# A change to a kernel

A Trainium2 kernel in raw Bass for eight cores. Each change is traced through the code before it is run; then its result is given, and at the end why.

## The inputs

The reference program's inputs, by name, type and shape, before any split over the cores:

~~~text
L0_attn_x: float32 [8, 2048, 1024]
L0_attn_time_decay: float32 [64]
L0_attn_time_first: float32 [64]
L0_attn_key_w: float32 [64, 1024]
L0_attn_value_w: float32 [64, 1024]
L0_attn_output_w: float32 [1024, 64]
L0_attn_time_shift_gates: float32 [1024]
L0_attn_ln_w: float32 [1024]
L0_attn_ln_b: float32 [1024]
L0_ffn_W1: float32 [4096, 1024]
L0_ffn_b1: float32 [4096]
L0_ffn_W2: float32 [1024, 4096]
L0_ffn_b2: float32 [1024]
L1_attn_W_x: float32 [2048, 1024]
L1_attn_b_x: float32 [2048]
L1_attn_W_dt: float32 [1024, 1024]
L1_attn_b_dt: float32 [1024]
L1_attn_A_log: float32 [1024]
L1_ffn_weight: float32 [1024, 1024]
~~~

## The kernel

This version passes the check below. Parts that the changes do not touch are left out, as marked.

~~~python
import contextlib
import numpy as np
import ml_dtypes
import concourse.bass as bass
import concourse.mybir as mybir
from concourse.bass_utils import run_bass_kernel_spmd
F32 = mybir.dt.float32
BF16 = mybir.dt.bfloat16
FP8 = mybir.dt.float8e4
I32 = mybir.dt.int32
Alu = mybir.AluOpType
Act = mybir.ActivationFunctionType
# ... lines 13 to 20 left out
B, S, D, N, FF = 8, 2048, 1024, 64, 4096
DC = D // 128
J = FF // 128
G = 4
GW = S // G
TT = GW // 128
class Chain:
    def __init__(self, sem):
        self.sem, self.n = sem, 0
    def __call__(self, ins):
        ins.then_inc(self.sem, 1)
        self.n += 1
        return self.n
def build_core():
# ... lines 35 to 39 left out
    x_in = I("x", [S, D])
    xT = I("xT", [D, S])
    w1p = I("w1p", [128, J * 1024])
    w2p = I("w2p", [128, J * 1024])
    l1p = I("l1p", [128, 32 * 1024])
    kvt = I("kvt", [128, 2 * DC * N])
    owt = I("owt", [N, D])
# ... lines 47 to 52 left out
    outs["outT"] = nc.dram_tensor("outT", [D, S], F32, kind="ExternalOutput").ap()
    outT = outs["outT"]
    with contextlib.ExitStack() as EX:
        E = EX.enter_context
        fence = E(nc.sbuf_tensor("fence", [128, 212800], mybir.dt.uint8))
        BASE = 16512
        ZU = 1024
        XB = ZU + 32 * 4096
        Y = XB + 4 * 8192
        YT = Y + 8192
        YX = YT + 9 * 2048
        CB = YX + 3 * 2048 + 2 * 2048 + 2048 + 4096 + 2048
        HOLE = ZU + 31 * 4096 + 3072
        def at(name, off, shape, dt):
            return nc.alloc_sbuf_tensor_at(name, shape, dt, offset=BASE + off)
        w1all = at("w1f", ZU, [128, J * 1024], F32)
        w1f = [w1all[:, 1024 * p:1024 * (p + 1)] for p in range(J)]
        w1q = [at("w1q%d" % p, ZU + 4096 * p - 1024, [128, 1024], FP8) for p in range(J)]
        hq = [at("hq%d" % p, ZU + 4096 * p, [128, GW], BF16) for p in range(J)]
# ... lines 72 to 79 stand in the diff
        x1n = (at("x1n0", YT, [128, D], F32), at("x1n1", YT + 4 * 2048, [128, D], F32))
        xn1t = at("xn1tok", YT + 2 * 2048, [128, D], BF16)
        qt = at("qtok", YT + 3 * 2048, [128, D], BF16)
        xr = [at("xring%d" % k, YX + 2048 * k, [128, GW], F32) for k in range(3)]
        sg = [at("sgate%d" % k, YX + 3 * 2048 + 2048 * k, [128, GW], F32) for k in range(2)]
# ... lines 85 to 91 stand in the diff
        xtok = [at("xtok%d" % k, YX + 2048 * k, [128, D], BF16) for k in range(2)]
        xs = [at("xs%d" % k, YX + 4096 + 1024 * k, [128, GW], BF16) for k in range(2)]
        mixt = [at("mixt%d" % k, YX + 6144 + 2048 * k, [128, GW], F32) for k in range(2)]
        sqx = [at("sqx%d" % k, YX + 10240 + 1024 * k, [128, GW], BF16) for k in range(2)]
        kvs = at("kvs", YX + 12288, [128, 2 * DC * N], F32)
        AT = {n: at("at_" + n, YT + 2048 * i, [N, GW], F32) for i, n in
              enumerate(("msq", "rs", "kr", "vr", "kv", "st"))}
        o = CB
        identb = at("identb", o, [128, 128], BF16)
# ... lines 101 to 106 left out
        absc = at("absc", o + 2176, [128, 80], F32)
        bst = at("bst", o + 2496, [128, 48], F32)
        mv = at("mv", o + 2688, [128, 8], F32)
        rs4 = at("rs4", o + 2720, [128, 8], F32)
# ... lines 111 to 114 left out
        b2v, b1v = vp[:, 32:40], vp[:, 40:72]
        tdv, tfv = vp[0:N, 72:73], vp[0:N, 73:74]
        bdt, bx = vp[:, 74:82], vp[:, 82:98]
        gsig, gsig1m, aneg, atmp = sm[:, 0:8], sm[:, 8:16], sm[:, 16:24], sm[:, 24:32]
# ... lines 119 to 126 left out
        ps = E(nc.psum_tensor("ps", [128, 4096], F32))
        def bank(b):
            return ps[:, 512 * b:512 * (b + 1)]
        def pair(b):
            return ps[:, 512 * b:512 * (b + 2)]
# ... lines 132 to 146 stand in the diff
        s_sum, s_scm, s_scd = sem("wsum"), sem("scale_mm"), sem("scale_ready")
        s_tw1, s_td1, s_tw, s_td = sem("w1_int"), sem("w1_tern"), sem("w_int"), sem("w_tern")
        s_f1, s_gelu, s_f2, s_silu = sem("ffn1_mm"), sem("gelu"), sem("ffn2_mm"), sem("ep_silu")
        s_o, s_t, s_x1, s_cast = sem("o_mm"), sem("ep_mul"), sem("ep_add"), sem("x1_bf")
        s_t1s, s_bn2, s_rs2, s_nm2 = sem("ln2_tr_stat"), sem("ln2_stat"), sem("ln2_rstd"), sem("ln2_nmr")
        s_t1, s_n1, s_n2, s_amx = sem("ln2_tr"), sem("ln2_norm"), sem("ln2_norm_bf"), sem("ln2_amax")
        s_q1, s_q2, s_dg, s_rho = sem("q_round"), sem("q_bf"), sem("rho_diag"), sem("rho_mm")
        s_t2, s_t3, s_e2, s_e3, s_rrow = sem("xn1_tr"), sem("q_tr"), sem("xn1_evac"), sem("q_evac"), sem("rho_row")
        s_l1 = sem("l1_mm")
        s_z, s_bt, s_ct, s_E, s_dA = sem("z_out"), sem("b_out"), sem("c_out"), sem("e_held"), sem("dta")
        s_cc = sem("c_min")
        s_ez, s_ln, s_alp, s_tanh, s_gate = sem("exp_z"), sem("dt_made"), sem("alpha"), sem("tanh_c"), sem("gate")
        s_v, s_h, s_abv, s_abh, s_y = sem("v_made"), sem("h_scan"), sem("abs_v"), sem("abs_h"), sem("y_made")
        s_c = sem("dve_chain")
# ... lines 161 to 171 stand in the diff
            c, w = b // 4, b % 4
            return 48 + (c, 8 + c, 16 + c, 24 + c)[w]
        def act_abs(i):
# ... lines 175 to 202 stand in the diff
                        e.wait_ge(s_td, q - 32 + 1)
                    elif q < 96:
                        if act_abs(q - 64):
                            e.wait_ge(s_absa, n_abs(q - 64, True))
# ... lines 207 to 209 left out
                        e.wait_ge(s_td, q - 64 + 1)
                i = r % 32
                src = (w2p if r < 64 else l1p)[:, i * 1024:(i + 1) * 1024]
                e.dma_start(out=stg[k][:], in_=src).then_inc(s_S[k], 16)
# ... lines 214 to 219 stand in the diff
                    m = e.matmul(ps[0:N, 128 + h:129 + h], kvs[:, h * 512 + c * N:h * 512 + (c + 1) * N], lnb[:, c:c + 1],
                                 start=(c == 0), stop=(c == DC - 1))
            m.then_inc(s_su, 1)
            e.wait_ge(s_d0, 1)
            for h in range(2):
                for c in range(DC):
# ... lines 226 to 246 stand in the diff
                    st, sp = c == 0, c == DC - 1
                    n = a * DC + c
                    e.wait_ge(s_xs, n + 1)
                    e.matmul(bank(kb)[0:N, :], kvp[:, c * N:(c + 1) * N], xs[n % 2][:], start=st, stop=sp)
                    e.matmul(bank(kb + 1)[0:N, :], kvp[:, 512 + c * N:512 + (c + 1) * N], xs[n % 2][:], start=st, stop=sp)
                    e.matmul(bank(kb + 2)[0:N, :], oned[:], xs[n % 2][:], start=st, stop=sp)
                    e.matmul(bank(kb + 3)[0:N, :], oned[:], sqx[n % 2][:], start=st, stop=sp)._wait_ge(s_sq, n + 1).then_inc(s_kvm, 1)
            def scale(b, n, k):
                e.matmul(ps[:, 512 * b:512 * b + 1], onesf[:], wsum[n], start=True, stop=True)._wait_ge(s_sum, k + 1).then_inc(s_scm, 1)
            scale(3, "w1", 0)
            def ffn1(g, p):
# ... lines 258 to 265 left out
                m.then_inc(s_f1, 1)
            def ffn2(g, c):
                b = 4 + c % 2
                if c >= 2:
                    e.wait_ge(s_silu, g * DC + c - 1)
                else:
                    e.wait_ge(s_gelu, (g + 1) * J)
                for j in range(J):
                    m = e.matmul(bank(b), w2q[j][:, c * 128:(c + 1) * 128], hq[j][:], start=(j == 0), stop=(j == J - 1))
                m.then_inc(s_f2, 1)
            def omm(g, c, b):
                i = g * DC + c
                e.wait_ge(s_silu, i + 1)
                if c >= 2 and g:
                    e.wait_ge(s_t, i - 1)
                e.matmul(bank(b), owb[:, c * 128:(c + 1) * 128], states[:, g * GW:(g + 1) * GW], start=True, stop=True).then_inc(s_o, 1)
# ... lines 282 to 299 left out
            def tr_stat(g, tt):
# ... lines 301 to 303 left out
                if tt == 0:
                    e.wait_ge(s_cast, (g + 1) * DC)
                    e.wait_ge(s_t, (g + 1) * DC)
# ... lines 307 to 319 left out
            def tr_back(g, tt, q):
                if q:
                    e.wait_ge(s_e2, 4 * g + tt + 1)
                elif tt:
                    e.wait_ge(s_e3, 4 * g + tt)
                src = qt if q else xn1t
                e.wait_ge(s_q2 if q else s_n2, 4 * g + tt + 1)
                for c in range(DC):
                    m = e.matmul(ps[:, 3072 + 128 * c:3072 + 128 * (c + 1)], src[:, c * 128:(c + 1) * 128], identb[:],
                                 start=True, stop=True)
                m.then_inc(s_t3 if q else s_t2, 1)
                if q:
                    e.matmul(ps[:, 1536 + 128 * tt:1536 + 128 * (tt + 1)], onesf[:], diag[:], start=True, stop=True)._wait_ge(
                        s_dg, 4 * g + tt + 1).then_inc(s_rho, 1)
            def ln2_at(g, p):
                if 4 <= p < 8:
# ... lines 336 to 345 stand in the diff
            scale(3, "w2", 1)
            e.wait_ge(s_scd, 2)
            for j in range(J):
                e.wait_ge(s_td, j + 1)
                if j == 0:
                    e.wait_ge(s_gelu, J)
                for c in range(DC):
                    m = e.matmul(bank(c), w2q[j][:, c * 128:(c + 1) * 128], hq[j][:], start=(j == 0), stop=(j == J - 1))
                    if j == J - 1:
# ... lines 355 to 361 stand in the diff
                    ln2_at(g - 1, p)
                    if g == 1 and p < 3:
                        e.wait_ge(s_t, p + 1)
                    if g == 3 and p == 0:
                        e.wait_ge(s_xback, 16)
# ... lines 367 to 372 stand in the diff
                        scale(4, WN[k], k)
                        e.wait_ge(s_scd, k + 1)
                e.wait_ge(s_e3, 4 * g)
                e.wait_ge(s_rrow, g)
                e.wait_ge(s_gelu, (g + 1) * J)
                for c in range(DC):
                    if c >= 2:
                        omm(g, c - 2, 6 + c % 2)
# ... lines 381 to 383 left out
                omm(g, 7, 7)
            for p in range(J):
                ln2_at(G - 1, p)
            e.wait_ge(s_e3, 4 * G)
            e.wait_ge(s_rrow, G)
            for c in range(DC):
                l1(G - 1, c)
        @blk.vector
        def _(e):
            e.memset(c_eps, 1e-5)
# ... lines 394 to 399 stand in the diff
            n = dv(e.tensor_scalar(netf, etf, -1.0, None, Alu.mult)._wait_ge(s_a0, 6))
            e.tensor_copy(bvv, ps[0:N, 129:130])._wait_ge(s_su, 1)
            e.wait_ge(s_c, n)
            e.tensor_mul(ekb, netf, ps[0:N, 128:129])
            for c in range(DC):
                for h in range(2):
                    m = e.tensor_scalar(kvs[:, h * 512 + c * N:h * 512 + (c + 1) * N], kvs[:, h * 512 + c * N:h * 512 + (c + 1) * N],
                                        lnw[:, c:c + 1], None, Alu.mult)
            m.then_inc(s_d0, 1)
            e.tensor_copy(owb[:], owf[:])._wait_ge(s_owin, 16).then_inc(s_ow, 1)
            e.wait_ge(s_su, 2)
            e.wait_ge(s_d0, 1)
            for c in range(DC):
                for h in range(2):
# ... lines 414 to 456 stand in the diff
                    s_mt, n + 1).then_inc(s_xs, 1)
            def post(a, st):
                kb = 4 * (a % 2)
                if st == 0:
# ... lines 461 to 463 left out
                    e.tensor_sub(AT["rs"][:], bank(kb + 3)[0:N, :], AT["msq"][:])._wait_ge(s_am, 4 * a + 1).then_inc(s_dp, 1)
                elif st == 1:
                    if a:
                        e.wait_ge(s_dp, 4 * a - 1)
                    e.tensor_mul(AT["kr"][:], bank(kb)[0:N, :], AT["rs"][:])._wait_ge(s_am, 4 * a + 3).then_inc(s_dp, 1)
                    n = dv(e.tensor_mul(AT["vr"][:], bank(kb + 1)[0:N, :], AT["rs"][:]))
                    return n
                elif st == 2:
                    e.wait_ge(s_c, dv.n)
                    e.scalar_tensor_tensor(AT["kv"][:], AT["vr"][:], bvv, AT["kr"][:], Alu.add, Alu.mult)._wait_ge(
                        s_am, 4 * a + 4).then_inc(s_dp, 1)
                    if a:
                        e.wait_ge(s_stb, a)
                        n = dv(e.tensor_copy(stc, AT["st"][:, GW - 1:GW]))
# ... lines 478 to 488 stand in the diff
            def scale(n, k, src, numel, eps, op1):
                m = dv(e.tensor_reduce(wsum[n], src, AxX, Alu.add))
                e.wait_ge(s_c, m)
                e.nop().then_inc(s_sum, 1)
                return lambda b: scale2(n, k, b, numel, eps, op1)
            def scale2(n, k, b, numel, eps, op1):
                m = dv(e.tensor_scalar(wscl[n], ps[:, 512 * b:512 * b + 1], 1.0 / numel, eps, Alu.mult, op1)._wait_ge(s_scm, k + 1))
                e.reciprocal(wrec[n], wscl[n])._wait_ge(s_c, m).then_inc(s_scd, 1)
# ... lines 497 to 503 left out
            def clip(T):
                r = 32 + T if T < 32 else 64 + T
                dst = w2q[T] if T < 32 else l1q[T - 32]
                e.tensor_scalar(dst[:], stg[s_slot(r)].bitcast(I32)[:], 1.0, -1.0, Alu.min, Alu.max, saturate=False)._wait_ge(
                    s_tw, T + 1).then_inc(s_td, 1)
            def absw(col, r, s):
                e.tensor_reduce(absc[:, col:col + 1], stg[s_slot(r)][:], AxX, Alu.add, apply_absolute_value=True)._wait_ge(
                    s_S[s_slot(r)], s_cnt(r)).then_inc(s, 1)
            for p in range(J):
                clip1(p)
                if p in (1, 3, 5):
                    post(G - 1, (p - 1) // 2)
                absw(16 + p, p, s_abs2)
            e.wait_ge(s_abs2, 32)
            scale("w2", 1, absc[:, 16:48], D * FF, 1e-8, Alu.max)(3)
            for T in range(32):
# ... lines 520 to 530 stand in the diff
                if k:
                    e.wait_ge(s_alp, k)
                e.wait_ge(s_rrow, g + 1)
                e.scalar_tensor_tensor(L["z"][:], bank(0), wscl["dt"], rrow[:], Alu.mult, Alu.mult)._wait_ge(s_l1, 4 * k + 1).then_inc(s_z, 1)
                e.scalar_tensor_tensor(L["bu"][:], bank(1), wscl["x"], rrow[:], Alu.mult, Alu.mult)._wait_ge(s_l1, 4 * k + 2).then_inc(s_bt, 1)
                n = dv(e.tensor_scalar(L["bu"][:], L["bu"][:], bx[:, c:c + 1], 5.0, Alu.add, Alu.min)._wait_ge(s_bt, k + 1))
                if k >= 2:
                    e.wait_ge(s_acc[k % 2], 16 * (k // 2))
                e.scalar_tensor_tensor(cb[:], bank(2), wscl["x"], rrow[:], Alu.mult, Alu.mult)._wait_ge(s_l1, 4 * k + 3).then_inc(s_ct, 1)
                e.tensor_scalar(cb[:], cb[:], bx[:, 8 + c:9 + c], 5.0, Alu.add, Alu.min)._wait_ge(s_ct, k + 1).then_inc(s_cc, 1)
                e.tensor_scalar(L["z"][:], L["z"][:], E_LO, E_HI, Alu.max, Alu.min)._wait_ge(s_ez, k + 1).then_inc(s_E, 1)
                return n
            def l1_rec_a(g, c, n):
                k = g * DC + c
                e.tensor_scalar(L["al"][:], L["z"][:], aneg[:, c:c + 1], -10.0, Alu.mult, Alu.max)._wait_ge(s_ln, k + 1).then_inc(s_dA, 1)
                e.wait_ge(s_c, n)
                return dv(e.scalar_tensor_tensor(L["bu"][:], L["bu"][:], -5.0, L["z"][:], Alu.max, Alu.mult))
            def l1_rec_b(g, c, n):
                k = g * DC + c
                e.wait_ge(s_c, n)
                e.tensor_mul(L["v"][:], L["al"][:], L["bu"][:])._wait_ge(s_alp, k + 1).then_inc(s_v, 1)
                if k:
                    e.wait_ge(s_y, k)
                e.tensor_tensor_scan(L["h"][:], L["al"][:], L["v"][:], hcar[:, c:c + 1] if g else 0.0, Alu.mult, Alu.add)._wait_ge(
# ... lines 555 to 557 left out
            def l1_tail(g, c, n):
# ... lines 559 to 561 left out
                m = dv(e.scalar_tensor_tensor(L["ha"][:], L["ha"][:], P_MIN, L["v"][:], Alu.max, Alu.max)._wait_ge(s_abh, k + 1))
                e.wait_ge(s_c, m)
                m = dv(e.tensor_tensor_scan(L["ha"][:], L["al"][:], L["ha"][:], mcar[:, c:c + 1] if g else 1.0, Alu.mult, Alu.is_ge))
# ... lines 565 to 568 left out
                m2 = dv(e.scalar_tensor_tensor(cb[:], cb[:], -T5, L["h"][:], Alu.max, Alu.mult)._wait_ge(s_tanh, k + 1))
                e.wait_ge(s_c, m2)
                m2 = dv(e.tensor_mul(cb[:], cb[:], L["ha"][:]))
                if g < G - 1:
                    e.tensor_copy(mcar[:, c:c + 1], L["ha"][:, GW - 1:GW])
                e.wait_ge(s_c, m2)
                e.tensor_mul(cb[:], cb[:], L["gt"][:])._wait_ge(s_gate, k + 1).then_inc(s_y, 1)
            def stat2(g, tt):
                b = 4 + 2 * (tt % 2)
                e.bn_stats(bst[:, 12 * tt:12 * tt + 6], bank(b))._wait_ge(s_t1s, 4 * g + tt + 1)
# ... lines 579 to 581 left out
                e.bn_aggr(mv[:, 2 * tt:2 * tt + 2], bst[:, 12 * tt:12 * tt + 12])._wait_ge(s_c, n).then_inc(s_bn2, 1)
# ... lines 583 to 588 left out
            def amax2(g, tt):
# ... lines 590 to 592 left out
                n = dv(e.tensor_reduce(amx[:, 4 * tt:4 * tt + 1], x1n[tt % 2][:], AxX, Alu.max, apply_absolute_value=True)._wait_ge(s_n1, i + 1))
                n = dv(e.tensor_scalar(amx[:, 4 * tt:4 * tt + 1], amx[:, 4 * tt:4 * tt + 1], 1e-5, None, Alu.max)._wait_ge(s_c, n))
# ... lines 595 to 621 left out
            for g in range(1, G + 1):
# ... lines 623 to 633 left out
                if g == 1:
                    e.wait_ge(s_absa, 8)
# ... lines 636 to 659 left out
        def _(e):
            e.wait_ge(s_const, 80)
            e.activation(gsig, tsg, Act.Sigmoid).then_inc(s_a0, 1)
            e.activation(atmp, alog, Act.Abs).then_inc(s_a0, 1)
            e.activation(atmp, atmp, Act.Exp, scale=-1.0)._wait_ge(s_a0, 2).then_inc(s_a0, 1)
            e.activation(atmp, atmp, Act.Ln, bias=1.0)._wait_ge(s_a0, 3).then_inc(s_a0, 1)
            e.activation(wv, tdv, Act.Exp).then_inc(s_a0, 1)
            e.activation(etf, tfv, Act.Exp).then_inc(s_a0, 1)
            def abs1(i):
                if i == 0:
                    e.wait_ge(s_ow, 1)
# ... lines 671 to 683 stand in the diff
                e.wait_ge(s_nm, q + 1)
                for u in range(2):
# ... lines 686 to 697 stand in the diff
                    if a:
                        e.wait_ge(s_dp, 4 * a - 3)
                    e.activation(AT["msq"][:], bank(kb + 2)[0:N, :], Act.Square)._wait_ge(s_kvm, DC * (a + 1)).then_inc(s_am, 1)
                elif st == 1:
                    e.activation(AT["rs"][:], AT["rs"][:], Act.Ln, bias=c_eps[0:N, :])._wait_ge(s_dp, 4 * a + 1).then_inc(s_am, 1)
                    e.activation(AT["rs"][:], AT["rs"][:], Act.Exp, scale=-0.5)._wait_ge(s_am, 4 * a + 2).then_inc(s_am, 1)
                elif st == 2:
# ... lines 705 to 711 stand in the diff
                    post(a - 1, c // 2)
# ... lines 713 to 719 stand in the diff
                abs1(i1)
                i1 += 1
            post(G - 1, 0)
            def tern1(p):
                e.activation(w1f[p].bitcast(I32), w1f[p], Act.Copy, scale=wrec["w1"]).then_inc(s_tw1, 1)
            def tern(T):
                r = 32 + T if T < 32 else 64 + T
                k = s_slot(r)
                nm = "w2" if T < 32 else l1_kind(T - 32)
                e.activation(stg[k].bitcast(I32)[:], stg[k][:], Act.Copy, scale=wrec[nm])._wait_ge(s_S[k], s_cnt(r)).then_inc(s_tw, 1)
            def gelu(g, p):
                q = g * J + p
                if g and p == 0:
                    e.wait_ge(s_f2, g * DC)
                e.activation(hq[p][:], bank(p % 3), Act.Gelu, bias=b1v[:, p:p + 1])._wait_ge(s_f1, q + 1).then_inc(s_gelu, 1)
# ... lines 735 to 737 left out
            for p in range(J):
                if p + 2 < J:
                    tern1(p + 2)
                if p in (1, 3, 5):
                    post(G - 1, (p + 1) // 2)
                gelu(0, p)
            e.wait_ge(s_scd, 2)
            for T in range(32):
# ... lines 746 to 757 stand in the diff
                    e.wait_ge(s_absa, n_abs(i, True) - 1)
                e.activation(qt[:], stg[s_slot(r)][:], Act.Abs, accum_out=absc[:, l1_col(i):l1_col(i) + 1])._wait_ge(
                    s_S[s_slot(r)], s_cnt(r)).then_inc(s_absa, 1)
            def rstd2(g):
                e.wait_ge(s_bn2, 4 * g + 4)
                vv = mv.rearrange("p (k two) -> p k two", two=2)
                e.activation(rs4[:, 0:4], vv[:, :, 1], Act.Ln, bias=c_eps).then_inc(s_rs2, 1)
                e.activation(rs4[:, 0:4], rs4[:, 0:4], Act.Exp, scale=-0.5)._wait_ge(s_rs2, 2 * g + 1).then_inc(s_rs2, 1)
            def norm2(g, tt):
                i = 4 * g + tt
                if tt == 0:
                    e.wait_ge(s_nm2, g + 1)
                    if g:
                        e.wait_ge(s_y, g * DC)
                    e.wait_ge(s_rs2, 2 * g + 2)
                if i >= 2:
                    e.wait_ge(s_q2, i - 1)
                e.activation(x1n[tt % 2][:], pair(4), Act.Identity, scale=rs4[:, tt:tt + 1], bias=rs4[:, 4 + tt:5 + tt])._wait_ge(
                    s_t1, i + 1).then_inc(s_n1, 1)
                if i:
                    e.wait_ge(s_t2, i)
                e.activation(xn1t[:], pair(4), Act.Identity, scale=rs4[:, tt:tt + 1], bias=rs4[:, 4 + tt:5 + tt]).then_inc(s_n2, 1)
            def qround(g, tt):
                i = 4 * g + tt
                e.activation(x1n[tt % 2][:], x1n[tt % 2][:], Act.Identity, scale=amx[:, 4 * tt + 1:4 * tt + 2], bias=c_m23)._wait_ge(
                    s_amx, i + 1).then_inc(s_q1, 1)
            def back(g, tt, q):
                i = 4 * g + tt
                dst = X[QS[g]] if q else X[g]
                if q and tt == 0 and g == 0:
                    e.wait_ge(s_spill, 16)
                e.activation(dst[:, :, tt * 128:(tt + 1) * 128], pair(6).rearrange("p (c t) -> p c t", t=128), Act.Copy)._wait_ge(
                    s_t3 if q else s_t2, i + 1).then_inc(s_e3 if q else s_e2, 1)
                if q and tt == TT - 1:
                    e.activation(rrow[:], bank(3), Act.Copy)._wait_ge(s_rho, i + 1).then_inc(s_rrow, 1)
            def ln2_at(g, p):
                if p == 8:
                    rstd2(g)
                if p >= 9 and (p - 9) % 4 == 0 and (p - 9) // 4 < TT:
                    norm2(g, (p - 9) // 4)
                if p >= 11 and (p - 11) % 4 == 0 and (p - 11) // 4 < TT:
                    qround(g, (p - 11) // 4)
                if p >= 12 and (p - 12) % 4 == 0 and (p - 12) // 4 < TT:
                    back(g, (p - 12) // 4, False)
                if p >= 15 and (p - 15) % 4 == 0 and (p - 15) // 4 < TT:
# ... lines 803 to 809 left out
            for g in range(1, G + 1):
                for p in range(J):
# ... lines 812 to 815 left out
                    if g > 1 and p == 3:
                        cast(g - 1, 7)
                    if g < G:
                        gelu(g, p)
                    if g == 1 and act_abs(p):
                        absa(p)
                    ln2_at(g - 1, p)
                if g == 1:
                    for k in range(2, 5):
                        e.wait_ge(s_scd, k + 1)
                    for b in range(4):
                        tern(32 + b)
                for s in range(DC):
                    k = (g - 1) * DC + s
                    e.activation(L["z"][:], L["z"][:], Act.Exp, bias=bdt[:, s:s + 1])._wait_ge(s_z, k + 1).then_inc(s_ez, 1)
# ... lines 831 to 833 left out
                    e.activation(L["z"][:], L["z"][:], Act.Ln, bias=1.0)._wait_ge(s_E, k + 1).then_inc(s_ln, 1)
                    e.activation(L["al"][:], L["al"][:], Act.Exp)._wait_ge(s_dA, k + 1).then_inc(s_alp, 1)
# ... lines 836 to 840 left out
                    e.activation(cbuf[k % 2][:], cbuf[k % 2][:], Act.Tanh)._wait_ge(s_cc, k + 1).then_inc(s_tanh, 1)
                    if k:
                        e.wait_ge(s_y, k)
                    e.activation(L["gt"][:], bank(3), Act.Silu, scale=wscl["f"])._wait_ge(s_l1, 4 * k + 4).then_inc(s_gate, 1)
                    e.activation(L["ha"][:], L["h"][:], Act.Abs)._wait_ge(s_h, k + 1).then_inc(s_abh, 1)
                    e.activation(L["v"][:], L["v"][:], Act.Abs).then_inc(s_abv, 1)
                    if g < G and s >= 3:
                        cast(g, s - 3)
                if g < G:
# ... lines 850 to 881 stand in the diff
                        add((g - 1) * DC + s - 1)
                    if g < G and s >= 2:
                        xstore(g * DC + s - 2)
                    if g < G and s >= 3:
                        xload(g * DC + s)
                if g == 1:
                    e.wait_ge(s_l1, 4 * DC)
                    e.dma_start(out=X[3][:], in_=xnsp).then_inc(s_xback, 16)
                add((g - 1) * DC + 7)
                if g < G:
                    xstore(g * DC + 6)
                    xstore(g * DC + 7)
                    for i in range(3):
# ... lines 895 to 902 stand in the diff
    def A(n):
        return np.asarray(inputs[n], f32)
    def blocks(w):
        o, i = w.shape
# ... lines 907 to 910 left out
    common = dict(
        w1p=np.ascontiguousarray(blocks(A("L0_ffn_W1")).reshape(128, -1)),
        w2p=np.ascontiguousarray(A("L0_ffn_W2").T.reshape(J, 128, D).transpose(1, 0, 2).reshape(128, -1)),
        l1p=np.ascontiguousarray(l1.reshape(128, -1)),
        kvt=np.ascontiguousarray(np.concatenate(kv, axis=1)),
        owt=np.ascontiguousarray(A("L0_attn_output_w").T),
# ... lines 917 to 940 left out
~~~

## The check

Each version is built for the chip and then run in the instruction-level simulator with its race detector on. The run must end, and the outputs must be finite and agree with the reference within bounds. A version can fail by a data race, a semaphore race, a deadlock, NaN or inf, wrong values, a read of memory that it has not written, or a refusal by the build. The simulator fills memory that was never written with NaN and refuses most reads of bytes that still belong to an earlier tile.

## Change 1, to the kernel above

~~~diff
--- before.py
+++ after.py
@@ -72,8 +72,8 @@
         w2q = [at("w2q%d" % p, ZU + 4096 * p + 1024, [128, 1024], FP8) for p in range(J)]
         l1q = [at("l1q%d" % p, ZU + 4096 * p + 2048, [128, 1024], FP8) for p in range(32)]
         X = [at("xslot%d" % g, XB + 8192 * g, [128, DC, GW], BF16) for g in range(G)]
-        SOFF = (Y, Y + 4096, YT + 6 * 2048)
-        stg = [at("stage%d" % k, SOFF[k], [128, 1024], F32) for k in range(3)]
+        SOFF = (Y, Y + 4096, YT + 6 * 2048, XB, XB + 4096)
+        stg = [at("stage%d" % k, SOFF[k], [128, 1024], F32) for k in range(5)]
         L = {n: at("l1_" + n, YT + 2048 * i, [128, GW], F32) for i, n in
              enumerate(("z", "bu", "v", "c0", "h", "ha", "al", "gt", "c1"))}
         cbuf = (L["c0"], L["c1"])
@@ -85,7 +85,7 @@
         rrow = at("rhorow", YX + 5 * 2048, [128, GW], F32)
         states = at("states", YX + 6 * 2048, [N, S], BF16)
         owb = at("owb", YX + 8 * 2048, [N, D], BF16)
-        xt = [at("xtile%d" % k, Y + 4096 * k, [128, D], F32) for k in range(5)]
+        xt = [at("xtile%d" % t, ZU + 4096 * (21 + t) if t < 11 else Y + 4096 * (t - 11), [128, D], F32) for t in range(16)]
         owf = at("owf", YT + 6 * 2048, [N, D], F32)
         dump = at("absdump", YT + 6 * 2048, [128, 2048], BF16)
         kvp = at("kvp", YT + 8 * 2048, [128, 2 * DC * N], BF16)
@@ -132,15 +132,15 @@
         def sem(name):
             return E(nc.semaphore(name))
         s_const, s_kvin, s_owin = sem("const_in"), sem("kv_in"), sem("ow_in")
-        s_xin = [sem("x_in%d" % k) for k in range(5)]
+        s_xin = [sem("x_in%d" % t) for t in range(16)]
         s_w1in = [sem("w1_in%d" % k) for k in range(8)]
-        s_S = [sem("stage_in%d" % k) for k in range(3)]
+        s_S = [sem("stage_in%d" % k) for k in range(5)]
         s_spill, s_xback = sem("xn_spilled"), sem("xn_back")
-        s_xr, s_xst = [sem("xr_in%d" % k) for k in range(3)], [sem("x1_out%d" % k) for k in range(3)]
+        s_xr, s_xst = [sem("xr_in%d" % k) for k in range(8)], [sem("x1_out%d" % k) for k in range(8)]
         s_acc = [sem("y_added%d" % k) for k in range(2)]
         s_a0, s_d0, s_su, s_ow = sem("act_setup"), sem("dve_setup"), sem("setup_mm"), sem("ow_cast")
         s_bn, s_rs, s_nm, s_xt = sem("ln1_stat"), sem("ln1_rstd"), sem("ln1_nmr"), sem("ln1_norm")
-        s_tp, s_ev = sem("ln1_tr"), sem("ln1_evac")
+        s_tp, s_ev, s_eva = sem("ln1_tr"), sem("ln1_evac_dve"), sem("ln1_evac_act")
         s_mt, s_xs, s_sq, s_kvm = sem("mix_half"), sem("mix_made"), sem("mix_sq"), sem("kv_mm")
         s_am, s_dp, s_stb = sem("attn_act"), sem("attn_dve"), sem("states_bf")
         s_ab1, s_abs2, s_absa, s_absd = sem("abs_w1"), sem("abs_w2"), sem("abs_l1_act"), sem("abs_l1_dve")
@@ -161,11 +161,13 @@
         dv = Chain(s_c)
         blk = E(nc.Block())
         def s_slot(r):
+            if 32 <= r < 64:
+                return (r - 32) % 5
             return r % 3 if r < 96 else r % 2
         def s_cnt(r):
             return 16 * len([q for q in range(r + 1) if s_slot(q) == s_slot(r)])
         def s_prev(r):
-            return max([q for q in range(r) if s_slot(q) == s_slot(r)])
+            return max([q for q in range(r) if s_slot(q) == s_slot(r)], default=-1)
         def l1_kind(b):
             return ("dt", "x", "x", "f")[b % 4]
         def l1_col(b):
@@ -175,28 +177,40 @@
             return i % 4 == 3
         def n_abs(i, act):
             return len([q for q in range(i + 1) if act_abs(q) == act])
+        def xk(i):
+            return i if i < 8 else (i - 8) % 3
+        def xrb(i):
+            return xr[xk(i)] if xk(i) < 3 else L[("z", "bu", "v", "c0", "h")[i - 3]]
+        def xr_cnt(i):
+            return 16 * len([q for q in range(i + 1) if xk(q) == xk(i)])
+        def sgb(i):
+            return (sg[0], sg[1], L["ha"], L["c1"])[i % 4] if i < 8 else sg[i % 2]
         QS = (3, 0, 1, 2)
         @blk.sync
         def _(e):
             for dst, src in ((identb, c_identb), (identf, c_ident), (onesf, c_ones), (oned, c_oned)):
                 e.dma_start(out=dst[:], in_=src).then_inc(s_const, 16)
             e.dma_start(out=vp[:, 0:98], in_=vpk).then_inc(s_const, 16)
-            e.dma_start(out=xt[0][:], in_=x_in[0:128, :]).then_inc(s_xin[0], 16)
-            e.dma_start(out=kvs[:], in_=kvt).then_inc(s_kvin, 16)
+            for t in range(16):
+                e.dma_start(out=xt[t][:], in_=x_in[t * 128:(t + 1) * 128, :]).then_inc(s_xin[t], 16)
+                if t == 7:
+                    e.dma_start(out=kvs[:], in_=kvt).then_inc(s_kvin, 16)
             e.dma_start(out=owf[:], in_=owt).then_inc(s_owin, 16)
-            for t in range(1, 16):
-                if t >= 5:
-                    e.wait_ge(s_xt, t - 4)
-                e.dma_start(out=xt[t % 5][:], in_=x_in[t * 128:(t + 1) * 128, :]).then_inc(s_xin[t % 5], 16)
+            for i in range(8):
+                if i >= 5:
+                    e.wait_ge(s_xt, 4 * i - 17)
+                e.dma_start(out=w1all[:, 4096 * i:4096 * (i + 1)], in_=w1p[:, i * 4096:(i + 1) * 4096]).then_inc(s_w1in[i], 16)
             for r in range(128):
                 k = s_slot(r)
-                if r < 3:
+                q = s_prev(r)
+                if q < 0:
                     if k == 2:
                         e.wait_ge(s_ab1, 16)
+                    elif k < 2:
+                        e.wait_ge(s_xt, 16)
                     else:
-                        e.wait_ge(s_xt, 16)
+                        e.wait_ge(s_f1, J)
                 else:
-                    q = s_prev(r)
                     if q < 32:
                         e.wait_ge(s_abs2, q + 1)
                     elif q < 64:
@@ -214,6 +228,18 @@
         @blk.tensor
         def _(e):
             e.wait_ge(s_const, 80)
+            for t in range(16):
+                if t >= 2:
+                    if t % 2 == 0:
+                        e.wait_ge(s_ev, t // 2)
+                    else:
+                        e.wait_ge(s_eva, t // 2)
+                e.wait_ge(s_xt, t + 1)
+                b = 4 + 2 * (t % 2)
+                for c in range(DC):
+                    m = e.matmul(ps[:, 512 * b + 128 * c:512 * b + 128 * (c + 1)], xtok[t % 2][:, c * 128:(c + 1) * 128], identb[:],
+                                 start=True, stop=True)
+                m.then_inc(s_tp, 1)
             e.wait_ge(s_kvin, 16)
             for h in range(2):
                 for c in range(DC):
@@ -226,21 +252,13 @@
                     m = e.matmul(ps[:, h * N:(h + 1) * N], onesf[:], kvs[:, h * 512 + c * N:h * 512 + (c + 1) * N],
                                  start=(c == 0), stop=(c == DC - 1))
             m.then_inc(s_su, 1)
-            for t in range(16):
-                if t >= 2:
-                    e.wait_ge(s_ev, t - 1)
-                e.wait_ge(s_xt, t + 1)
-                b = 4 + 2 * (t % 2)
-                for c in range(DC):
-                    m = e.matmul(ps[:, 512 * b + 128 * c:512 * b + 128 * (c + 1)], xtok[t % 2][:, c * 128:(c + 1) * 128], identb[:],
-                                 start=True, stop=True)
-                m.then_inc(s_tp, 1)
             for a in range(G):
                 kb = 4 * (a % 2)
                 if a >= 2:
                     e.wait_ge(s_dp, 4 * (a - 1))
                 elif a == 1:
-                    e.wait_ge(s_ev, 16)
+                    e.wait_ge(s_ev, 8)
+                    e.wait_ge(s_eva, 8)
                 else:
                     e.wait_ge(s_d0, 2)
                 for c in range(DC):
@@ -336,10 +354,10 @@
                     tr_stat(g, p - 4)
                 if p >= 10 and (p - 10) % 4 == 0 and (p - 10) // 4 < TT:
                     tr_norm(g, (p - 10) // 4)
-                if p >= 12 and (p - 12) % 4 == 0 and (p - 12) // 4 < TT:
-                    tr_back(g, (p - 12) // 4, False)
-                if p >= 15 and (p - 15) % 4 == 0 and (p - 15) // 4 < TT:
-                    tr_back(g, (p - 15) // 4, True)
+                if p >= 13 and (p - 13) % 4 == 0 and (p - 13) // 4 < TT:
+                    tr_back(g, (p - 13) // 4, False)
+                if p >= 16 and p % 4 == 0 and (p - 16) // 4 < TT:
+                    tr_back(g, (p - 16) // 4, True)
             e.wait_ge(s_scd, 1)
             for p in range(J):
                 ffn1(0, p)
@@ -355,7 +373,7 @@
                         m.then_inc(s_f2, 1)
             e.wait_ge(s_stb, G)
             e.wait_ge(s_ow, 1)
-            for c in range(DC):
+            for c in range(4):
                 omm(0, c, c)
             for g in range(1, G):
                 for p in range(J):
@@ -367,6 +385,9 @@
                     if g > 1 and p == 0:
                         e.wait_ge(s_gate, (g - 1) * DC)
                     ffn1(g, p)
+                    if g == 1 and p < 2:
+                        omm(0, 4 + 2 * p, 4 + 2 * p)
+                        omm(0, 5 + 2 * p, 5 + 2 * p)
                 if g == 1:
                     e.wait_ge(s_n2, 4)
                     for k in range(2, 5):
@@ -394,6 +415,31 @@
             e.memset(c_m23, M23)
             e.memset(zero, 0.0)
             e.wait_ge(s_const, 80)
+            def evac(t):
+                b = 4 + 2 * (t % 2)
+                g, tt = t // TT, t % TT
+                e.tensor_copy(X[g][:, :, tt * 128:(tt + 1) * 128], pair(b).rearrange("p (c t) -> p c t", t=128))._wait_ge(
+                    s_tp, t + 1).then_inc(s_ev, 1)
+            for q in range(8):
+                for u in range(2):
+                    t = 2 * q + u
+                    k = t % 4
+                    if t >= 4:
+                        e.wait_ge(s_bn, t - 3)
+                    e.bn_stats(bst[:, 12 * k:12 * k + 6], xt[t][:, 0:512])._wait_ge(s_xin[t], 16)
+                    n = dv(e.bn_stats(bst[:, 12 * k + 6:12 * k + 12], xt[t][:, 512:1024]))
+                    if t >= 4:
+                        e.wait_ge(s_xt, t - 3)
+                    e.bn_aggr(mv[:, 2 * k:2 * k + 2], bst[:, 12 * k:12 * k + 12])._wait_ge(s_c, n).then_inc(s_bn, 1)
+                kk = 2 * (q % 2)
+                e.wait_ge(s_bn, 2 * q + 2)
+                for u in range(2):
+                    m = e.scalar_tensor_tensor(rs4[:, 4 + kk + u:5 + kk + u], mv[:, 2 * (kk + u):2 * (kk + u) + 1], -1.0,
+                                               rs4[:, kk + u:kk + u + 1], Alu.mult, Alu.mult)._wait_ge(s_rs, 2 * q + 2)
+                m.then_inc(s_nm, 1)
+                if q:
+                    evac(2 * q - 2)
+            evac(14)
             e.tensor_scalar(gsig1m, gsig, 1.0, -1.0, Alu.subtract, Alu.mult)._wait_ge(s_a0, 1)
             n = dv(e.scalar_tensor_tensor(aneg, alog, 0.0, atmp, Alu.max, Alu.add)._wait_ge(s_a0, 4))
             e.tensor_scalar(aneg, aneg, -1.0, None, Alu.mult)._wait_ge(s_c, n)
@@ -414,43 +460,11 @@
                     m = e.scalar_tensor_tensor(kvp[:, h * 512 + c * N:h * 512 + (c + 1) * N], ps[:, h * N:(h + 1) * N], -1.0 / D,
                                                kvs[:, h * 512 + c * N:h * 512 + (c + 1) * N], Alu.mult, Alu.add)
             m.then_inc(s_d0, 1)
-            def evac(t):
-                b = 4 + 2 * (t % 2)
-                g, tt = t // TT, t % TT
-                e.tensor_copy(X[g][:, :, tt * 128:(tt + 1) * 128], pair(b).rearrange("p (c t) -> p c t", t=128))._wait_ge(
-                    s_tp, t + 1).then_inc(s_ev, 1)
-            for q in range(8):
-                for u in range(2):
-                    t = 2 * q + u
-                    k = t % 4
-                    if t >= 4:
-                        e.wait_ge(s_bn, t - 3)
-                    e.bn_stats(bst[:, 12 * k:12 * k + 6], xt[t % 5][:, 0:512])._wait_ge(s_xin[t % 5], 16 * (t // 5 + 1))
-                    n = dv(e.bn_stats(bst[:, 12 * k + 6:12 * k + 12], xt[t % 5][:, 512:1024]))
-                    if t >= 4:
-                        e.wait_ge(s_xt, t - 3)
-                    e.bn_aggr(mv[:, 2 * k:2 * k + 2], bst[:, 12 * k:12 * k + 12])._wait_ge(s_c, n).then_inc(s_bn, 1)
-                if q:
-                    evac(2 * q - 2)
-                kk = 2 * (q % 2)
-                e.wait_ge(s_bn, 2 * q + 2)
-                for u in range(2):
-                    m = e.scalar_tensor_tensor(rs4[:, 4 + kk + u:5 + kk + u], mv[:, 2 * (kk + u):2 * (kk + u) + 1], -1.0,
-                                               rs4[:, kk + u:kk + u + 1], Alu.mult, Alu.mult)._wait_ge(s_rs, 2 * q + 2)
-                m.then_inc(s_nm, 1)
-                if q:
-                    evac(2 * q - 1)
-            evac(14)
-            evac(15)
-            def mix_a(n):
+            def mix_b(n):
                 a, c = n // DC, n % DC
                 if n == 0:
-                    e.wait_ge(s_ev, 16)
-                if n >= 2:
-                    e.wait_ge(s_xs, n - 1)
-                e.tensor_scalar(mixt[n % 2][:], X[(a + 2) % G][:, c, :], gsig[:, c:c + 1], None, Alu.mult).then_inc(s_mt, 1)
-            def mix_b(n):
-                a, c = n // DC, n % DC
+                    e.wait_ge(s_ev, 8)
+                    e.wait_ge(s_eva, 8)
                 if n >= 2:
                     e.wait_ge(s_kvm, n - 1)
                 e.scalar_tensor_tensor(xs[n % 2][:], X[a][:, c, :], gsig1m[:, c:c + 1], mixt[n % 2][:], Alu.mult, Alu.add)._wait_ge(
@@ -478,11 +492,8 @@
                         e.wait_ge(s_c, n)
                     e.tensor_tensor_scan(AT["st"][:], wv.broadcast_to([N, GW]), AT["kv"][:], stc if a else 0.0, Alu.mult, Alu.add)._wait_ge(
                         s_dp, 4 * a + 3).then_inc(s_dp, 1)
-            mix_a(0)
             for n in range(32):
                 a, c = n // DC, n % DC
-                if n + 1 < 32:
-                    mix_a(n + 1)
                 mix_b(n)
                 if a and c in (1, 3, 5):
                     post(a - 1, (c - 1) // 2)
@@ -520,11 +531,10 @@
                 clip(T)
             def ep(g, c, b):
                 i = g * DC + c
-                k = i % 3
                 e.wait_ge(s_o, i + 1)
-                e.tensor_mul(sg[i % 2][:], bank(b), sg[i % 2][:])._wait_ge(s_silu, i + 1).then_inc(s_t, 1)
-                e.wait_ge(s_xr[k], 16 * (i // 3 + 1))
-                e.tensor_add(xr[k][:], sg[i % 2][:], xr[k][:])._wait_ge(s_t, i + 1).then_inc(s_x1, 1)
+                e.tensor_mul(sgb(i)[:], bank(b), sgb(i)[:])._wait_ge(s_silu, i + 1).then_inc(s_t, 1)
+                e.wait_ge(s_xr[xk(i)], xr_cnt(i))
+                e.tensor_add(xrb(i)[:], sgb(i)[:], xrb(i)[:])._wait_ge(s_t, i + 1).then_inc(s_x1, 1)
             def l1_evac(g, c):
                 k = g * DC + c
                 cb = cbuf[k % 2]
@@ -671,13 +681,14 @@
                 else:
                     e.wait_ge(s_ab1, i)
                 e.activation(dump[:], w1all[:, 2048 * i:2048 * (i + 1)], Act.Abs, accum_out=absc[:, i:i + 1])._wait_ge(s_w1in[i // 2], 16).then_inc(s_ab1, 1)
-            def w1dma(i):
-                e.dma_start(out=w1all[:, 4096 * i:4096 * (i + 1)], in_=w1p[:, i * 4096:(i + 1) * 4096]).then_inc(s_w1in[i], 16)
+            def evac(t):
+                b = 4 + 2 * (t % 2)
+                g, tt = t // TT, t % TT
+                e.activation(X[g][:, :, tt * 128:(tt + 1) * 128], pair(b).rearrange("p (c t) -> p c t", t=128), Act.Copy)._wait_ge(
+                    s_tp, t + 1).then_inc(s_eva, 1)
             for q in range(8):
                 kk = 2 * (q % 2)
                 e.wait_ge(s_bn, 2 * q + 2)
-                if q >= 2:
-                    e.wait_ge(s_xt, 2 * q - 2)
                 vv = mv.rearrange("p (k two) -> p k two", two=2)
                 e.activation(rs4[:, kk:kk + 2], vv[:, kk:kk + 2, 1], Act.Ln, bias=c_eps).then_inc(s_rs, 1)
                 e.activation(rs4[:, kk:kk + 2], rs4[:, kk:kk + 2], Act.Exp, scale=-0.5)._wait_ge(s_rs, 2 * q + 1).then_inc(s_rs, 1)
@@ -686,12 +697,14 @@
                     t = 2 * q + u
                     if t >= 2:
                         e.wait_ge(s_tp, t - 1)
-                    e.activation(xtok[t % 2][:], xt[t % 5][:], Act.Identity, scale=rs4[:, kk + u:kk + u + 1],
+                    e.activation(xtok[t % 2][:], xt[t][:], Act.Identity, scale=rs4[:, kk + u:kk + u + 1],
                                  bias=rs4[:, 4 + kk + u:5 + kk + u])._wait_ge(s_rs, 2 * q + 2).then_inc(s_xt, 1)
-                w1dma(q)
-                if q >= 6:
-                    abs1(2 * (q - 6))
-                    abs1(2 * (q - 6) + 1)
+                if q:
+                    evac(2 * q - 1)
+                if q >= 5:
+                    abs1(2 * (q - 5))
+                    abs1(2 * (q - 5) + 1)
+            evac(15)
             def post(a, st):
                 kb = 4 * (a % 2)
                 if st == 0:
@@ -705,7 +718,7 @@
                     e.activation(AT["kr"][:], AT["kr"][:], Act.Exp, scale=netf, bias=ekb)._wait_ge(s_dp, 4 * a + 2).then_inc(s_am, 1)
                 else:
                     e.activation(states[:, a * GW:(a + 1) * GW], AT["st"][:], Act.Copy)._wait_ge(s_dp, 4 * a + 4).then_inc(s_stb, 1)
-            i1 = 4
+            i1 = 6
             for n in range(32):
                 a, c = n // DC, n % DC
                 if a and c in (0, 2, 4, 6):
@@ -713,7 +726,7 @@
                 if n >= 2:
                     e.wait_ge(s_kvm, n - 1)
                 e.activation(sqx[n % 2][:], xs[n % 2][:], Act.Square)._wait_ge(s_xs, n + 1).then_inc(s_sq, 1)
-                if n % 5 in (1, 3) and i1 < 16:
+                if n % 3 == 1 and i1 < 16:
                     abs1(i1)
                     i1 += 1
             while i1 < 16:
@@ -746,12 +759,14 @@
                 tern(T)
             def silu(g, c, b):
                 i = g * DC + c
-                if i >= 2:
+                if i >= 8:
                     e.wait_ge(s_x1, i - 1)
-                e.activation(sg[i % 2][:], bank(b), Act.Silu, bias=b2v[:, c:c + 1])._wait_ge(s_f2, i + 1).then_inc(s_silu, 1)
+                elif i >= 4:
+                    e.wait_ge(s_x1, i - 3)
+                e.activation(sgb(i)[:], bank(b), Act.Silu, bias=b2v[:, c:c + 1])._wait_ge(s_f2, i + 1).then_inc(s_silu, 1)
             def cast(g, c):
                 i = g * DC + c
-                e.activation(X[g][:, c, :], xr[i % 3][:], Act.Copy)._wait_ge(s_x1, i + 1).then_inc(s_cast, 1)
+                e.activation(X[g][:, c, :], xrb(i)[:], Act.Copy)._wait_ge(s_x1, i + 1).then_inc(s_cast, 1)
             def absa(i):
                 r = 64 + i
                 if i > 3:
@@ -850,32 +865,43 @@
                     silu(g, 7, 5)
         @blk.gpsimd
         def _(e):
+            def mix_a(n):
+                a, c = n // DC, n % DC
+                if n >= 2:
+                    e.wait_ge(s_xs, n - 1)
+                e.tensor_scalar(mixt[n % 2][:], X[(a + 2) % G][:, c, :], gsig[:, c:c + 1], None, Alu.mult).then_inc(s_mt, 1)
             def xload(i):
                 if i >= G * DC:
                     return
-                g, c, k = i // DC, i % DC, i % 3
-                if i >= 3:
-                    e.wait_ge(s_cast, i - 2)
-                    e.wait_ge(s_xst[k], 16 * (i // 3))
-                e.dma_start(out=xr[k][:], in_=xT[c * 128:(c + 1) * 128, g * GW:(g + 1) * GW]).then_inc(s_xr[k], 16)
+                g, c = i // DC, i % DC
+                if i >= 8:
+                    q = max(q for q in range(i) if xk(q) == xk(i))
+                    e.wait_ge(s_cast, q + 1)
+                    e.wait_ge(s_xst[xk(i)], xr_cnt(q))
+                e.dma_start(out=xrb(i)[:], in_=xT[c * 128:(c + 1) * 128, g * GW:(g + 1) * GW]).then_inc(s_xr[xk(i)], 16)
             def xstore(i):
-                g, c, k = i // DC, i % DC, i % 3
-                e.dma_start(out=outT[c * 128:(c + 1) * 128, g * GW:(g + 1) * GW], in_=xr[k][:])._wait_ge(s_x1, i + 1).then_inc(s_xst[k], 16)
+                g, c = i // DC, i % DC
+                e.dma_start(out=outT[c * 128:(c + 1) * 128, g * GW:(g + 1) * GW], in_=xrb(i)[:])._wait_ge(s_x1, i + 1).then_inc(s_xst[xk(i)], 16)
             def add(k):
                 g, c = k // DC, k % DC
-                e.wait_ge(s_xst[k % 3], 16 * (k // 3 + 1))
+                e.wait_ge(s_xst[xk(k)], xr_cnt(k))
                 e.dma_start(out=outT[c * 128:(c + 1) * 128, g * GW:(g + 1) * GW], in_=cbuf[k % 2][:], accum_op=Alu.add)._wait_ge(
                     s_y, k + 1).then_inc(s_acc[k % 2], 16)
-            e.wait_ge(s_ev, 16)
+            e.wait_ge(s_a0, 1)
+            e.wait_ge(s_ev, 8)
+            e.wait_ge(s_eva, 8)
+            for n in range(32):
+                mix_a(n)
             e.wait_ge(s_xs, 32)
             e.dma_start(out=xnsp, in_=X[3][:]).then_inc(s_spill, 16)
             e.wait_ge(s_kvm, 32)
             e.wait_ge(s_stb, G)
-            for i in range(3):
+            for i in range(8):
                 xload(i)
             for i in range(DC):
                 xstore(i)
-                xload(i + 3)
+            for i in range(8, 11):
+                xload(i)
             for g in range(1, G + 1):
                 for s in range(DC):
                     if s >= 1:
@@ -895,8 +921,8 @@
                         xload((g + 1) * DC + i)
             for k in range(2):
                 e.wait_ge(s_acc[k], 16 * 16)
-            for k in range(3):
-                e.wait_ge(s_xst[k], 16 * len([i for i in range(32) if i % 3 == k]))
+            for k in range(8):
+                e.wait_ge(s_xst[k], 16 * len([i for i in range(32) if xk(i) == k]))
     return nc, ins, outs
 def _host_layout(inputs):
     f32 = np.float32
~~~

### Trace

1. Hunks, in the diff's order.
 - `SOFF`/`stg`: five stages, numbers 3 and 4 at XB and XB+4096.
 - `xt`: 16 tiles, eleven in w1 pages 21 to 31, five from Y.
 - Semaphores: 16 `s_xin`, 5 `s_S`, 8 `s_xr`/`s_xst`, new `s_eva`.
 - `s_slot`, `s_prev`: modulo 5 for rows 32 to 63, default -1.
 - Helpers `xk`, `xrb`, `xr_cnt`, `sgb`; sync queue: all x loads, kvs, owf, then the w1 DMAs, then the stage guards.
 - PE: transposes moved before the setup matmuls, waits split between `s_ev` and `s_eva`; `tr_back` one trip later; `omm(0, 4..7)` moved into g=1.
 - DVE: LN1 loop moved before the setup block; `mix_a` removed; `ep` uses the helpers.
 - ACT: `w1dma` removed, odd evacuations added, the `s_xt` wait removed, `abs1` from q=5; `silu`/`cast` helpers.
 - Pool: `mix_a` added, x1 ring rewritten, final waits.

2. x tiles against the w1 loads. ZU is 1024 and each page 4096 bytes. Load i=5 covers pages 20 to 23, holding xt0 to xt2, and waits `s_xt >= 4*5-17 = 3`. Load 6 covers pages 24 to 27 (xt3 to xt6) and waits 7. Load 7 covers 28 to 31 (xt7 to xt10) and waits 11. Each wait is exactly the last ACT read. The DVE reads come earlier, since ACT's normalisation follows `s_bn` through `s_rs`. Tiles xt11 to xt15 run from Y to YT+12288, where `owf` begins. No overlap.

3. Does dropping ACT's `e.wait_ge(s_xt, 2 * q - 2)` leave `rs4` open? At trip q, `kk` returns to the columns of q-2, last read by the Identity of t=2q-4 and 2q-3. ACT first waits `s_bn >= 2q+2`. The DVE `bn_aggr` for t=2q+1 is preceded by `e.wait_ge(s_xt, t - 3)`, which is 2q-2. For q=2 that is `s_xt >= 2`, so t=0 and 1 have been read. The removed wait is implied.

4. Transposes and evacuations. Even t uses banks 4 and 5, odd t banks 6 and 7. PE at t=2 waits `s_ev >= 1`, which is evac(0) on DVE; at t=3 it waits `s_eva >= 1`, which is evac(1) on ACT. At t=14 it waits `s_ev >= 7` (evac(12)), at t=15 `s_eva >= 7` (evac(13)). The two engines read different banks. ACT's xtok write at t waits `s_tp >= t-1`, the transpose that last read that slot. In trip q=1, DVE does `nm`, then evac(0), and ACT does xtok 2 and 3, then evac(1), which needs `s_tp >= 2`. Nothing cyclic there.

5. The setup block on DVE. After the change the order there is memsets, `s_const`, the loop over q=0..7, `evac(14)`, then `gsig1m` and on to `e.tensor_copy(owb[:], owf[:])._wait_ge(s_owin, 16).then_inc(s_ow, 1)`. That copy stays in its old place in the setup block, so it now issues after all eight trips. Who waits on `s_ow` before then? PE's `e.wait_ge(s_ow, 1)` before `omm(0, ...)` is late. The other wait is on ACT: `def abs1(i): if i == 0: e.wait_ge(s_ow, 1)`.

6. When does ACT reach abs1(0)? The new lines are `if q >= 5: abs1(2 * (q - 5))`, so at q=5 it calls abs1(0) inside its LN1 loop, after xtok 10 and 11 and evac(9). It then holds at `s_ow >= 1`. ACT's queue is strict FIFO by the Trainium skill's PSUM page, so trip q=6 cannot start past that wait.

7. Can DVE reach the copy while ACT holds? Running DVE forward with ACT stopped at q=5: ACT has incremented `s_rs` twice in each of trips 0 to 5, giving 12. DVE at q=5 needs `s_rs >= 12` for its two `nm` instructions; that holds. It then does evac(8). At q=6, t=12 and t=13 need `s_xt >= 9` and `>= 10`; ACT has reached 12, so both pass, and `s_bn` reaches 14. Next come the `nm` instructions with `_wait_ge(s_rs, 2 * q + 2)`, which is `s_rs >= 14`. Only ACT's Ln and Exp of q=6 raise it from 12 to 14, and they are behind abs1(0). DVE stops at q=6, and the owb copy lies after q=7, evac(14) and several setup instructions.

8. Could `s_ow` come from elsewhere? The copy is its only printed increment. The setup code up to the copy is printed in full, and the part of ACT's program before the wait is printed apart from the tail of `abs1` itself, which is in the diff. A DVE increment in any left-out later line would also sit behind the stopped trip. In the old code the setup block came before DVE's loop, so the copy needed `owf` and the setup matmuls but nothing from the loop, and ACT's abs1(0) at q=6 was harmless. The move reversed that order. ACT waits for DVE's copy, DVE waits for ACT's q=6 statistics: a cycle on every schedule.

9. Remaining places, briefly. Pool `mix_a(n)` waits `s_xs >= n-1`, freeing `mixt[n%2]`, and reads SBUF only, after `s_a0`, `s_ev` and `s_eva`; `mix_b` waits `s_mt >= n+1`. `xk` gives 0 to 7, then (i-8)%3, so tile 8 reuses slot 0 after cast 1 and store 1. `sgb(4)` reuses `sg[0]` after `s_x1 >= 1`. Stages 3 and 4 wait `s_f1 >= J`, and their XB bytes are X[0], which group 0's `ffn1` matmuls have read by then. About 24 more semaphores stay modest against the 256 on the core, of which some are reserved. All of these late uses come after the stop, and none of the early ones shows a race.

10. Weighing. The early accesses (tile loads, `rs4`, PSUM pairs 4 and 6) are ordered, so nothing earlier is expected to trip. The cycle between `abs1(0)` at ACT q=5 and `nm` at DVE q=6 is certain and does not depend on timing. The forecast is that the run stops with ACT at `s_ow >= 1`, DVE at `s_rs >= 14`, and the other queues waiting behind them.

Verdict before the run: it deadlocks (chance of passing: 2 in 100).

### Result

The version deadlocked.

~~~text
DeadlockException: Deadlock detected!
simulate(): machine quiescent with 8 timeline(s) still parked — deadlock:
  Core 0: DVE waits for ACT, ACT waits for DVE.
  Core 0: DVE is stuck at I-5136 (TensorScalarPtr, kernel.py:437): ln1_rstd (Sem157) is 12 and must be >= 14. ACT I-6876 (Activation, kernel.py:693) would add 1, but comes 5 instructions after I-6871, where ACT is stuck; 3 more instructions would add to it.
  Core 0: ACT is stuck at I-6871 (EventSemaphore, just before kernel.py:683): ow_cast (Sem155) is 0 and must be >= 1. DVE I-5177 (TensorCopy, kernel.py:455) would add 1, but comes 41 instructions after I-5136, where DVE is stuck.
  Core 0: PL is stuck at I-7741 (EventSemaphore, just before kernel.py:872): ln1_evac_dve (Sem161) is 5 and must be >= 8. DVE I-5138 (TensorCopy, kernel.py:421) would add 1, but comes 2 instructions after I-5136, where DVE is stuck; 2 more instructions would add to it.
  Core 0: SP is stuck at I-287 (EventSemaphore, just before kernel.py:227): ln1_norm (Sem159) is 12 and must be >= 16. ACT I-6880 (Activation, kernel.py:700) would add 1, but comes 9 instructions after I-6871, where ACT is stuck; 3 more instructions would add to it.
  Core 0: PE is stuck at I-664 (EventSemaphore, just before kernel.py:240): ln1_evac_dve (Sem161) is 5 and must be >= 6. DVE I-5138 (TensorCopy, kernel.py:421) would add 1, but comes 2 instructions after I-5136, where DVE is stuck; 2 more instructions would add to it.
~~~

## Trying a fix

Steps 5 to 8 found it: ACT I-6871 needs ow_cast 1 from I-5177, 41 instructions behind DVE's I-5136, which needs ln1_rstd 14. Printed code also leaves ring slots 3 to 7 unguarded: absa(3) writes qt, later norm2 x1n and xn1t, with no wait on those stores' s_xst.

~~~diff
--- before.py
+++ after.py
@@ -440,4 +440,6 @@
                 if q:
                     evac(2 * q - 2)
+                if q == 4:
+                    e.tensor_copy(owb[:], owf[:])._wait_ge(s_owin, 16).then_inc(s_ow, 1)
             evac(14)
             e.tensor_scalar(gsig1m, gsig, 1.0, -1.0, Alu.subtract, Alu.mult)._wait_ge(s_a0, 1)
@@ -453,5 +455,4 @@
                                         lnw[:, c:c + 1], None, Alu.mult)
             m.then_inc(s_d0, 1)
-            e.tensor_copy(owb[:], owf[:])._wait_ge(s_owin, 16).then_inc(s_ow, 1)
             e.wait_ge(s_su, 2)
             e.wait_ge(s_d0, 1)
@@ -769,4 +770,7 @@
                 e.activation(X[g][:, c, :], xrb(i)[:], Act.Copy)._wait_ge(s_x1, i + 1).then_inc(s_cast, 1)
             def absa(i):
+                if i == 3:
+                    for k in range(3, 8):
+                        e.wait_ge(s_xst[k], 16)
                 r = 64 + i
                 if i > 3:
~~~

At q == 4 the copy needs only the owf load, which no queue wait precedes, so abs1(0) at ACT's q = 5 is served. The store waits order absa(3) and everything after it behind slots 3 to 7. Their new risk is a cycle if a left-out line places ep(0, 7) behind absa(3), which is unlikely since PE waits for s_t 8 at p = 4. A further fault in the x1 ring or the late stages may still show. Chance of passing: 72 in 100.

The patched version failed with a data race.

~~~text
RaceCondition: Single-core race (core 0)
WRITE(qtok_193) without proper synchronization with prior op READ(qtok_193) which is PE instruction #995, but this WRITE is only synchronized with PE instructions through #994.
Prior Instruction I-1740 :  PE Matmult out=[dt.float32@ps_set+3072:[[4096, 128], [1, 128]]] in=[dt.bfloat16@identb_236_set:[[128, 128], [1, 128]], dt.bfloat16@qtok_193_set:[[1024, 128], [1, 128]]] start_tensor_calc=True stop_tensor_calc=True tile_size=(128, 128) tile_position=(0, 0) 
Current Instruction I-7165 : ACT Activation wait:S[stage_in1]>=384 out=[dt.bfloat16@qtok_193_set:[[1024, 128], [1, 1024]], dt.float32@absc_243_set+75:[[80, 128], [1, 1]]] in=[dt.float32@stage1_177_set:[[1024, 128], [1, 1024]], 0, 1, 0] func=ActivationFunctionType.Abs  update:S[abs_l1_act]++1
~~~

### A second try, on top of the first

The deadlock is gone, so the first cause held; another fault that it hid now shows. I-7165 is an absa call: its output column 75 is 48 + 24 + 3, so i = 15. It overwrites qt while PE I-1740, the last matmul of tr_back(0, 0, True), is unordered before it. The old PE code ran that call at p = 15 before ffn1(15), so ACT's gelu(0-based trip 15 of g = 1), through s_f1, covered it. The change moved it to p = 16, while absa(15) still comes after gelu only. The same holds for absa 19, 23 and 27 against tiles 1, 2 and 3. Each needs s_t3 at 1 to 4, which is (i - 11) // 4. absa(31) follows back's last s_t3 wait at p = 27. A wait in absa keeps the later trip.

~~~diff
--- before.py
+++ after.py
@@ -773,4 +773,6 @@
                     for k in range(3, 8):
                         e.wait_ge(s_xst[k], 16)
+                if 15 <= i < 31:
+                    e.wait_ge(s_t3, (i - 11) // 4)
                 r = 64 + i
                 if i > 3:
~~~

The wait orders absa after every PE read of the qt tile, and through s_q2 after DVE's write of it. PE reaches p = 16 needing ffn1(15), which gelu at p = 15 already required, and the round and evacuation of earlier ACT trips, so no cycle forms; the same holds for 19, 23 and 27. The next round comes later in ACT's queue. Left-out users of diag, or a later stage that the run has not reached, remain the risk. Chance of passing: 80 in 100.

The patched version passed the check.

The pass confirms both moves: the copy in trip q=4 and the `s_t3` wait that keeps qt until PE has read it. The patch cures both faults: `absa` 15, 19, 23 and 27 now wait for PE's last read of `qt`. The `s_xst` waits follow from printed overlaps, but no run tested them alone. In the second cause "the last matmul" is false: `ps_set+3072` means c = 0, the first. A chip was not run.

## Why change 1 failed

The rule comes from the code and the message: a wait cannot be met by an increment that sits behind another wait on an in-order queue, when that wait depends on the first. The passing kernel had the `s_ow` wait too, but its copy preceded DVE's loop.

The second fault has its own rule: an engine may rewrite a shared buffer only after a wait or an explicit drain that covers the last reader. `absa` had none of its own for `qt`. It borrowed the order from `gelu`'s `s_f1` wait while `tr_back` came before `ffn1` in the same trip; one trip later, that wait no longer covered it.

A chip would hang on the first fault too: the Trainium skill's PSUM page makes ScalarE and VectorE queues strict FIFO, and its hang guide lists unsatisfiable semaphore waits as a cause.

The trace in hindsight. The forecast of a deadlock was right, and steps 5 to 7 decided it. The stop settles the doubt in step 8: no left-out line supplied `s_ow`.

The trace missed the second fault, which the deadlock hid. Step 1 noted `tr_back` one trip later, but no step asked which ACT writes had leaned on its old place. Step 9 judged the early accesses and set the late ones aside.

Step 9 also did not test `xrb(6)`, which is `L["c0"]` at YT+6144, the same bytes as `qt`, which `absa` writes from g=1, p=3 on. By the printed lines the stores of ring slots 3 to 7 had no wait before ACT's writes there. The patched version has one, and no run shows that overlap failing.

To carry over. When a block holding a semaphore's only increment moves behind a loop on one engine, or the wait for it moves earlier into another engine's loop, find the trip in which each is reached and check that the increment's queue can get there without anything that the waiting engine does after its wait. When a read moves later in its queue, check every writer of its buffer for a wait that still covers it.
